# Reordered start-up: first key cast on the scalar engine, per-bias semaphores, later weight loads, and a new order for the one-time projections

A Trainium2 kernel in raw Bass, reviewed for correctness before it was run.

## The reference

~~~python
import numpy as np
import jax
import jax.numpy as jnp
def _softmax(x, axis=-1):
    return jax.nn.softmax(x, axis=axis)
def _gelu(x):
    return jax.nn.gelu(x, approximate=True)
def _silu(x):
    return jax.nn.silu(x)
def _sigmoid(x):
    return jax.nn.sigmoid(x)
def _layernorm(x, axis=-1, eps=1e-05):
    m = jnp.mean(x, axis=axis, keepdims=True)
    v = jnp.var(x, axis=axis, keepdims=True)
    return (x - m) / jnp.sqrt(v + eps)
def _scatter_add(tgt, idx, src, axis=0):
    return tgt.at[idx].add(src)
def _segment_sum(src, seg, n):
    return jax.ops.segment_sum(src, seg, n)
kernel_name = 'mk_seq_postln_d1_jaxref_r8_889007'
def setup_inputs(seed: int=0):
    np.random.seed(seed)
    _w = jnp.asarray
    def _L0_attn_setup():
        import jax, jax.numpy as jnp
        import numpy as np
        D_MODEL = 128
        N_HEADS = 16
        LAMBDA = 0.5
        EPS = 1e-09
        key = jax.random.key(seed)
        ks = jax.random.split(key, 5)
        B, L, D = (2, 256, D_MODEL)
        scale = 1.0 / np.sqrt(D)
        return {'x': jax.random.normal(ks[0], (B, L, D), dtype=jnp.float32), 'Wq': jax.random.normal(ks[1], (D, D), dtype=jnp.float32) * scale, 'bq': jnp.zeros((D,), dtype=jnp.float32), 'Wk': jax.random.normal(ks[2], (D, D), dtype=jnp.float32) * scale, 'bk': jnp.zeros((D,), dtype=jnp.float32), 'Wv': jax.random.normal(ks[3], (D, D), dtype=jnp.float32) * scale, 'bv': jnp.zeros((D,), dtype=jnp.float32), 'Wo': jax.random.normal(ks[4], (D, D), dtype=jnp.float32) * scale, 'bo': jnp.zeros((D,), dtype=jnp.float32)}
    _L0_attn_in = _L0_attn_setup()
    def _L0_ffn_setup():
        import jax, jax.numpy as jnp
        import numpy as np
        JITTER_EPS = 0.01
        def phi_routing(logits, jitter_eps=JITTER_EPS):
            m, sel = jax.lax.top_k(logits, 2)
            T, E = logits.shape
            m1 = m[:, :1]
            factor1 = jnp.maximum(jnp.abs(logits), m1)
            mask1 = (m1 - logits) / factor1 > 2.0 * jitter_eps
            p1 = jax.nn.softmax(jnp.where(mask1, -jnp.inf, logits), axis=-1)
            mult1 = jnp.take_along_axis(p1, sel[:, :1], axis=-1)
            m2 = m[:, 1:2]
            factor2 = jnp.maximum(jnp.abs(logits), m2)
            mask2 = (m2 - logits) / factor2 > 2.0 * jitter_eps
            drop_top1 = jnp.arange(E)[None, :] == sel[:, :1]
            p2 = jax.nn.softmax(jnp.where(mask2 | drop_top1, -jnp.inf, logits), axis=-1)
            mult2 = jnp.take_along_axis(p2, sel[:, 1:2], axis=-1)
            return (jnp.concatenate([mult1, mult2], axis=-1), sel)
        key = jax.random.key(seed)
        k = jax.random.split(key, 5)
        B, S, H, F, E = (1, 64, 128, 512, 8)
        return {'hidden_states': jax.random.normal(k[0], (B, S, H), jnp.float32), 'gate_w': jax.random.normal(k[1], (E, H), jnp.float32) * 0.02, 'w1': jax.random.normal(k[2], (E, F, H), jnp.float32) * 0.02, 'w2': jax.random.normal(k[3], (E, H, F), jnp.float32) * 0.02, 'w3': jax.random.normal(k[4], (E, F, H), jnp.float32) * 0.02}
    _L0_ffn_in = _L0_ffn_setup()
    _d = {'L0_attn_x': _L0_attn_in['x'], 'L0_attn_Wq': _L0_attn_in['Wq'], 'L0_attn_bq': _L0_attn_in['bq'], 'L0_attn_Wk': _L0_attn_in['Wk'], 'L0_attn_bk': _L0_attn_in['bk'], 'L0_attn_Wv': _L0_attn_in['Wv'], 'L0_attn_bv': _L0_attn_in['bv'], 'L0_attn_Wo': _L0_attn_in['Wo'], 'L0_attn_bo': _L0_attn_in['bo'], 'L0_ffn_gate_w': _L0_ffn_in['gate_w'], 'L0_ffn_w1': _L0_ffn_in['w1'], 'L0_ffn_w2': _L0_ffn_in['w2'], 'L0_ffn_w3': _L0_ffn_in['w3']}
    _x0 = _d['L0_attn_x']
    _d['L0_attn_x'] = jax.random.normal(jax.random.fold_in(jax.random.key(seed), 1), (16, 512, 128), dtype=_x0.dtype)
    del _x0
    return _d
def reference(L0_attn_x, L0_attn_Wq, L0_attn_bq, L0_attn_Wk, L0_attn_bk, L0_attn_Wv, L0_attn_bv, L0_attn_Wo, L0_attn_bo, L0_ffn_gate_w, L0_ffn_w1, L0_ffn_w2, L0_ffn_w3):
    def _L0_attn_ref(x, Wq, bq, Wk, bk, Wv, bv, Wo, bo):
        import jax, jax.numpy as jnp
        import numpy as np
        D_MODEL = 128
        N_HEADS = 16
        LAMBDA = 0.5
        EPS = 1e-09
        B, L, D = x.shape
        H = N_HEADS
        dk = D // H
        def heads(y):
            return y.reshape(B, L, H, dk).transpose(0, 2, 1, 3)
        Q = heads(x @ Wq.T + bq)
        K = heads(x @ Wk.T + bk)
        V = heads(x @ Wv.T + bv)
        scores = jnp.einsum('bhqd,bhkd->bhqk', Q, K) / jnp.sqrt(jnp.float32(dk))
        probs = jax.nn.softmax(scores, axis=-1)
        intervened = probs.at[:, :, :, 0].set(0.0)
        denom = jnp.clip(intervened.sum(axis=-1, keepdims=True), 1e-09, None)
        intervened = intervened / denom
        combined = probs + LAMBDA * (intervened - probs)
        attn_out = jnp.einsum('bhqk,bhkd->bhqd', combined, V)
        attn_out = attn_out.transpose(0, 2, 1, 3).reshape(B, L, D)
        return attn_out @ Wo.T + bo
    def _L0_ffn_ref(hidden_states, gate_w, w1, w2, w3):
        import jax, jax.numpy as jnp
        import numpy as np
        JITTER_EPS = 0.01
        def phi_routing(logits, jitter_eps=JITTER_EPS):
            m, sel = jax.lax.top_k(logits, 2)
            T, E = logits.shape
            m1 = m[:, :1]
            factor1 = jnp.maximum(jnp.abs(logits), m1)
            mask1 = (m1 - logits) / factor1 > 2.0 * jitter_eps
            p1 = jax.nn.softmax(jnp.where(mask1, -jnp.inf, logits), axis=-1)
            mult1 = jnp.take_along_axis(p1, sel[:, :1], axis=-1)
            m2 = m[:, 1:2]
            factor2 = jnp.maximum(jnp.abs(logits), m2)
            mask2 = (m2 - logits) / factor2 > 2.0 * jitter_eps
            drop_top1 = jnp.arange(E)[None, :] == sel[:, :1]
            p2 = jax.nn.softmax(jnp.where(mask2 | drop_top1, -jnp.inf, logits), axis=-1)
            mult2 = jnp.take_along_axis(p2, sel[:, 1:2], axis=-1)
            return (jnp.concatenate([mult1, mult2], axis=-1), sel)
        B, S, H = hidden_states.shape
        E = w1.shape[0]
        x = hidden_states.reshape(-1, H)
        logits = x @ gate_w.T
        routing_weights, selected = phi_routing(logits)
        T = x.shape[0]
        wte = jnp.zeros((T, E), x.dtype).at[jnp.arange(T)[:, None], selected].add(routing_weights)
        out = jnp.zeros_like(x)
        for e in range(E):
            h = jax.nn.silu(x @ w1[e].T) * (x @ w3[e].T)
            out = out + wte[:, e:e + 1] * (h @ w2[e].T)
        return out.reshape(B, S, H)
    x = L0_attn_x
    x = _layernorm(x + _L0_attn_ref(x, L0_attn_Wq, L0_attn_bq, L0_attn_Wk, L0_attn_bk, L0_attn_Wv, L0_attn_bv, L0_attn_Wo, L0_attn_bo), axis=-1)
    x = _layernorm(x + _L0_ffn_ref(x, L0_ffn_gate_w, L0_ffn_w1, L0_ffn_w2, L0_ffn_w3), axis=-1)
    return x
_drawn_inputs = setup_inputs
def setup_inputs(seed=0):
    import zlib
    import numpy as np
    out = dict(_drawn_inputs(seed))
    spreads = {'L0_attn_bq': (0.0, 0.756),
     'L0_attn_bk': (0.0, 0.8),
     'L0_attn_bv': (0.0, 0.1),
     'L0_attn_bo': (0.0, 0.1)}
    factors = {'L0_ffn_gate_w': 3.968, 'L0_ffn_w1': 3.481, 'L0_ffn_w2': 3.463, 'L0_ffn_w3': 3.464}
    for name, (base, spread) in spreads.items():
        noise = np.random.default_rng([zlib.crc32(name.encode()), seed]).standard_normal(out[name].shape)
        drawn = base * np.exp(spread * noise) if base else spread * noise
        out[name] = jnp.asarray(drawn.astype(out[name].dtype))
    for name, factor in factors.items():
        out[name] = (out[name] * factor).astype(out[name].dtype)
    return out
~~~

## The kernel before

This version passed the check below.

Parts that the change does not touch are left out, as marked.

~~~python
from contextlib import ExitStack
import numpy as np
import concourse.bass as bass
from concourse import mybir
P = 128
NB, L, D = 16, 512, 128
NH = 16
DK = D // NH
NT = NB * L
QC = L // P
HG = 4
NG = NH // HG
VW = 32
PARTS = 3
KR = PARTS * PARTS * DK
KPLANES = 2 * PARTS
MB = 3
MR = 2
E, F = 8, 512
FC = F // P
HALVES = 2
TK = HALVES * P
REGION = NT + TK
FULL = 2 * NT // TK - (E - 1)
TILES = FULL + (2 * NT - FULL * TK) // P + E - 1
ROUTED = NB - 3
FIRST = 2 * ROUTED * L // TK - (E - 1)
ROW = 132
SKIP = 1 << 20
IDLE = 24
WARMING = (16, 96)
EPS = 1e-5
JITTER2 = 0.02
SCALE = float(1.0 / np.sqrt(np.float32(DK)))
BIG = 3.0e38
def layer(nc, xT, x, wqT, wkT, wvT, woT, bq, bk, bv, bo, gateT, w1T, w3T, w2T, out):
    f32, bf16, i32 = mybir.dt.float32, mybir.dt.bfloat16, mybir.dt.int32
    ALU, ACT, AXX = mybir.AluOpType, mybir.ActivationFunctionType, mybir.AxisListType.X
    q_parts_d = nc.dram_tensor("q_parts_d", [2, PARTS, DK, NH * L], bf16).ap()
    k_parts_d = nc.dram_tensor("k_parts_d", [2, KPLANES, DK, NH * L], bf16).ap()
    y_d = nc.dram_tensor("y_d", [2 * NT, D], f32).ap()
    rows_d = nc.dram_tensor("rows_d", [E * REGION + E * TK, ROW], f32).ap()
# ... lines 43 to 46 left out
    with ctx:
        def sb(name, shape, dt=f32):
            return ctx.enter_context(nc.sbuf_tensor(name + "_sb", shape, dt))
        def sem(name):
            return ctx.enter_context(nc.semaphore(name))
        regions = [sb(f"region{n}", [P, E * F]) for n in range(4)]
        QS = [regions[n][:, :].bitcast(bf16).rearrange("p (h q) -> p h q", h=NH) for n in (0, 1)]
        KS = [regions[n][:, :].bitcast(bf16).rearrange("p (h q) -> p h q", h=NH) for n in (2, 3)]
        W1, W3, W2 = regions[0], regions[2], regions[1]
        pt_flat = [sb(f"probs{n}", [P, HG * QC * L]) for n in range(2)]
        PT = [t[:, :].rearrange("p (j c q) -> p j c q", j=HG, c=QC) for t in pt_flat]
# ... lines 58 to 72 left out
        QM, KM = ([t[:, n, :] for n in range(MB)] for t in maxima_sb)
        full = [sb(f"full_{n}", [P, L]) for n in "qk"]
        qk_parts = [sb(f"{n}_parts", [P, PARTS, L], bf16) for n in "qk"]
        VE = [sb(f"values{n}", [P, QC, NH, VW]) for n in range(2)]
# ... lines 77 to 81 left out
        TN = sb("TN", [P, NG, L // VW, VW])
# ... lines 83 to 91 left out
        LL = sb("logits", [P, 2, QC, E])
# ... lines 93 to 97 left out
        H = sb("H", [P, 2, QC, E])
# ... lines 99 to 110 left out
        XE = [sb(f"sent{n}", [P, QC, 2, ROW]) for n in range(2)]
# ... lines 112 to 125 left out
        def psum(name, banks):
            return ctx.enter_context(nc.psum_tensor(name, [P, banks, L], f32))
# ... lines 128 to 132 left out
        RING, YRING = 6, 3
        values_flat = VE[0][:, :, :, :].rearrange("p c h v -> p (c h v)")
        XG = [values_flat[:, n * HALVES * ROW:(n + 1) * HALVES * ROW].rearrange("p (w r) -> p w r", w=HALVES)
              for n in range(RING)]
        parts_flat = [t[:, :, :].rearrange("p t q -> p (t q)").bitcast(f32) for t in qk_parts]
        XGT = [parts_flat[1][:, n * TK:(n + 1) * TK] for n in range(2)]
        XB = [QM[0].bitcast(f32), QM[1].bitcast(f32),
              values_flat[:, RING * HALVES * ROW:RING * HALVES * ROW + TK], parts_flat[1][:, 2 * TK:3 * TK]]
        BRING = len(XB)
        at = 0
        SG = [carve(0, at + n * FC * TK, FC * TK).rearrange("p (c q) -> p c q", c=FC) for n in range(2)]
        at += 2 * FC * TK
        HH = [carve(0, at + n * FC * TK, FC * TK).rearrange("p (c q) -> p c q", c=FC) for n in range(2)]
        at += 2 * FC * TK
        YO = [carve(0, at + n * TK, TK).rearrange("p (w d) -> p w d", w=HALVES) for n in range(YRING)]
# ... lines 148 to 153 left out
        FRING, RRING, FSTATS = 8, 7, 4
# ... lines 155 to 157 left out
        RES = [regions[3][:, n * L:(n + 1) * L].rearrange("p (c d) -> p c d", c=QC) for n in range(RRING)]
        def statistics(at, words):
            first = RRING * L + FSTATS * QC * at
            return regions[3][:, first:first + FSTATS * QC * words]
        f_stats = statistics(0, 6).rearrange("p (n c w) -> p n c w", n=FSTATS, w=6)
        f_meanvar = statistics(6, 2).rearrange("p (n c w) -> p n c w", n=FSTATS, w=2)
        f_vareps, f_negmean, f_rstd, f_shift = (statistics(8 + n, 1).rearrange("p (n c) -> p n c", n=FSTATS)
                                                for n in range(4))
        sum_ps = [mx_ps[:, n, :] for n in range(4)] + [t[:, 0, :] for t in ring_ps]
        SUMS_HELD = len(sum_ps)
        s_weights_qk, s_weights_qk_last = sem("weights_qk"), 16 * 2
        s_biases_qk = sem("biases_qk")
        s_weights, s_weights_last = sem("weights"), 16 * 8
        s_const, s_woh = sem("constants"), sem("halved_wo")
        s_pre, s_logits, s_mags = sem("gate_sum_step"), sem("logits_done"), sem("magnitudes_done")
        s_ones = sem("rows_of_ones")
        s_pool_const, s_warm = sem("pool_constant"), sem("functions_loaded")
        s_xT, s_x = [sem(f"xT_loaded{n}") for n in range(2)], sem("x_loaded")
        s_split, s_split_step = sem("qk_split"), sem("qk_split_step")
        s_first_split, s_first_stored = sem("first_split"), [sem(f"first_{n}_stored") for n in "qk"]
        s_cleared = sem("values_and_rows_cleared")
        s_parts_stored, STORES = [sem(f"{n}_parts_stored") for n in "qk"], (16, 16 * 3)
        s_qk_loaded, UNIT_LOADS = [sem(f"qk_loaded{n}") for n in range(2 * NG)], 16 * 2
        s_maxima_in, MAXIMA_LOADS = [sem(f"maxima_operands_loaded{n}") for n in range(MB)], 16 * 2 * 2
# ... lines 182 to 207 left out
        UNITS, STEPS = NB * NG, 2 * QC
        PERIODS = range(-2, NB * NG)
        def is_unit(u):
            return 0 <= u < UNITS
        def is_seq(b):
            return 0 <= b < NB
        BEHIND = {(0, 3): ("k1", 2), (1, 3): ("v0", 1), (1, 5): ("v1", 1), (1, 7): ("px", -2),
                  (2, 5): ("wo0", -1), (2, 7): ("wo1", -1), (3, 3): ("q0", 3), (3, 5): ("q1", 3), (3, 7): ("k0", 3)}
        BEFORE = (("q0", 0), ("q1", 0), ("k0", 0), ("k1", 0))
        ONCE = {(-2, 1): ("gc", 0), (-2, 2): ("gw", 0), (-2, 3): ("v0", 0), (-2, 4): ("v1", 0), (-2, 5): ("q0", 1),
                (-2, 6): ("q1", 1), (-2, 7): ("k0", 1), (-1, 0): ("k1", 1)}
        ROUTE = {(0, 0): range(0, 3), (0, 2): range(3, 6), (0, 4): range(6, 9), (1, 0): range(9, 10), (1, 4): range(10, 13),
                 (2, 0): range(13, 16), (2, 4): range(16, 19), (3, 0): range(19, 20)}
        ring_at, ring_count = {}, 0
        for what in BEFORE:
            ring_at[what] = ring_count
            ring_count += 1
        for p in PERIODS:
            for k in range(STEPS):
                if is_unit(p):
                    ring_at["st", p, 2 * k] = ring_count
                    ring_at["st", p, 2 * k + 1] = ring_count + 1
                    ring_count += 2
                if k == 1 and is_unit(p + 1):
                    ring_at["mT", p + 1] = ring_count
                    ring_count += 1
                if (p, k) in ONCE:
# ... lines 235 to 241 left out
        TAIL_RING = {(1, 1): ("px", NB - 2), (5, 0): ("wo0", NB - 1), (5, 1): ("wo1", NB - 1),
                     (15, 1): ("px", NB - 1)}
        TAIL = ring_count
# ... lines 245 to 264 left out
        def score_keys(b, g):
            first = k_parts_d[b % 2, 1:1 + PARTS, :, HG * g * L:HG * (g + 1) * L]
            return bass.AP(first.tensor, first.offset, [[NH * L, PARTS * DK], [DK * NH * L, PARTS], [1, HG * L]])
        def maxima_rows(t, u, r):
            return t[u % MB][r:P:2, :]
        def maxima_queries(u):
            b, g = divmod(u, NG)
            first = q_parts_d[b % 2, 0:2, :, HG * g * L:HG * (g + 1) * L]
            return bass.AP(first.tensor, first.offset, [[L, HG], [NH * L, 2 * DK], [1, L]])
        def maxima_keys(u, r):
            b, g = divmod(u, NG)
            first = k_parts_d[b % 2, r:r + 2, :, HG * g * L:HG * (g + 1) * L]
            return bass.AP(first.tensor, first.offset, [[L, HG], [NH * L, 2 * DK], [1, L]])
        def split_no(b, which):
            return 2 * (b - 1) + which
        def split_done(b, which):
            return (s_first_split, 8 - which) if b == 0 else (s_split, split_no(b, which) + 1)
        def halves(t):
            return HALVES if t < FULL else 1
        def rows_in(t):
            return s_xg[t % RING], 16 * (t // RING + 1)
        def blocks_in(t):
            return s_xb_in[t % BRING], 16 * (P // VW) * (t // BRING + 1)
        def blocks(t):
            return XB[t % BRING][:, 0:P * halves(t)]
        def rows_out(t):
# ... lines 291 to 293 left out
        SPARE, SENT = 16, 16 * 2 * QC
        NORM, LN, RT, SENT_STEPS, OFFS = 8, 2 * QC, 20, QC + 3, QC + 1
        block = ctx.enter_context(nc.Block())
        @block.sync
        def _(sp):
            def load_xT(b):
                if is_seq(b - 2):
                    sp.wait_ge(s_ring_ready, ring_at["v1", b - 2] + 1)
                sp.dma_start(xT_sb[b % 2][:, :], xT[:, b * L:(b + 1) * L]).then_inc(s_xT[b % 2], 16)
            load_xT(0)
            sp.dma_start(wk_sb[:, :], wkT).then_inc(s_weights_qk, 16)
            load_xT(1)
            for dst, src in ((wvg_sb[:, 0:D], wvT), (gate_sb[:, :], gateT)):
                sp.dma_start(dst, src).then_inc(s_weights, 16)
            for j in range(HG):
                sp.dma_start(wo_sb[VW * j:VW * (j + 1), :],
                             woT.rearrange("(g j d) n -> j g d n", j=HG, d=DK)[j]).then_inc(s_weights, 16)
            sp.dma_start(bv_sb[:, :], bv.to_broadcast([P, D])).then_inc(s_weights, 16)
            sp.dma_start(bo_sb[:, :], bo.to_broadcast([P, D])).then_inc(s_weights, 16)
            def by_head(planes):
                return planes.rearrange("t d (h q) -> (d h) t q", q=L)
            def load_x(b):
                if is_seq(b - 1):
                    sp.wait_ge(s_ysum, b)
                sp.dma_start(x_sb[:, :, :], x_b[b]).then_inc(s_x, 16)
            def store_parts(b, which):
                sp.wait_ge(*split_done(b, which))
                if is_seq(b - 2):
                    for g in range(NG):
                        sp.wait_ge(*qk_loaded(NG * (b - 2) + g))
                if which == 0:
                    sp.dma_start(by_head(q_parts_d[b % 2]), qk_parts[0][:, :, :]).then_inc(s_parts_stored[0], 16)
                else:
                    for n, (i, j) in enumerate(((0, 1), (0, 2), (1, 0))):
                        parts = qk_parts[1][:, i:j + 1:j - i, :] if i < j else qk_parts[1][:, i::-1, :]
                        sp.dma_start(by_head(k_parts_d[b % 2, 2 * n:2 * n + 2]), parts).then_inc(s_parts_stored[1], 16)
            def load_maxima(u):
                b, g = divmod(u, NG)
                if g == 0:
                    for which in range(2):
                        sp.wait_ge(*(stored(b, which) if b > 0 else first_stored(which)))
                if u >= MB:
                    sp.wait_ge(s_mx_ready, QC * (u - MB + 1))
# ... lines 337 to 341 left out
            def load_qk(u):
# ... lines 343 to 346 left out
                if is_unit(u - 2 * NG):
                    sp.wait_ge(s_ring_ready, ring_at["st", u - 2 * NG, 15] + 1)
                else:
                    sp.wait_ge(s_ones, b % 2 + 1)
# ... lines 351 to 353 left out
            def move_negmax(u):
                b, g = divmod(u, NG)
                sp.wait_ge(s_m_split, u + 1)
                for t in range(MR):
                    sp.dma_start(QS[b % 2][KR + t:KR + t + 1, HG * g:HG * (g + 1), :]
                                 .rearrange("o h (c q) -> o (h c) q", c=QC),
                                 negmax_parts[u % 2][:, t, :]).then_inc(s_m_loaded[u % 2], 16)
            def load_weights(u, s_loaded, *weights):
                sp.wait_ge(s_ring_ready, ring_at["st", u, 15] + 1)
                words = slice(E * F // NG * (u % NG), E * F // NG * (u % NG + 1))
                for dst, src in weights:
                    sp.dma_start(dst[:, words], src[:, words]).then_inc(s_loaded, 16)
            sp.wait_ge(s_first_split, 3)
            sp.dma_start(by_head(q_parts_d[0, 0:2]), qk_parts[0][:, 0:2, :]).then_inc(s_first_stored[0], 16)
            sp.wait_ge(s_first_split, 4)
            sp.dma_start(by_head(k_parts_d[0, 2:3]), qk_parts[1][:, 0:1, :]).then_inc(s_first_stored[1], 16)
            sp.wait_ge(s_first_split, 6)
            sp.dma_start(by_head(k_parts_d[0, 0:2]), qk_parts[1][:, 0:2, :]).then_inc(s_first_stored[1], 16)
            load_maxima(0)
            load_maxima(1)
            sp.wait_ge(*split_done(0, 1))
            for plane in (3, 4, 5):
                sp.dma_start(by_head(k_parts_d[0, plane:plane + 1]), qk_parts[1][:, 5 - plane:6 - plane, :])\
                  .then_inc(s_parts_stored[1], 16)
            sp.wait_ge(*split_done(0, 0))
            sp.dma_start(by_head(q_parts_d[0, 2:3]), qk_parts[0][:, 2:3, :]).then_inc(s_parts_stored[0], 16)
            load_maxima(2)
            for u in (0, 1):
                load_qk(u)
# ... lines 383 to 468 left out
        def _(pe):
            def ring_bank(*what):
                n = ring_at[what]
                if n >= 3:
                    pe.wait_ge(s_ring_done, n - 2 if n < TAIL else n)
                return bank_of(n)
            def maxima(u, c):
# ... lines 476 to 494 left out
            def values(u, c):
                b, g = divmod(u, NG)
                if c == 0:
                    if u > 0:
                        pe.wait_ge(s_acc_drained, u)
                    pe.wait_ge(s_v_step, 3 * (b + 1))
                pe.wait_ge(s_ring_done, ring_at["st", u, (HG - 1) * QC + c] + 1)
                for j in range(HG):
                    last = nc.tensor.matmul(acc_ps[VW * j:VW * (j + 1), 0, :], VE[b % 2][:, c, HG * g + j, :],
# ... lines 504 to 511 left out
            def behind(name, b):
# ... lines 513 to 520 left out
                elif name == "gc":
                    pe.wait_ge(s_weights, s_weights_last)
                    pe.wait_ge(s_const, 1)
                    pe.wait_ge(s_woh, 1)
# ... lines 525 to 527 left out
                elif name == "gw":
                    pe.wait_ge(s_ring_done, ring_at["gc", b] + 1)
                    for n in range(2):
                        last = nc.tensor.matmul(bank[:, E * n:E * (n + 1)], ysum[:, n, :], wvg_sb[:, D:D + E],
# ... lines 532 to 537 left out
                elif name in ("wo0", "wo1"):
                    pe.wait_ge(s_at, b + 1)
                    if b == 0:
                        pe.wait_ge(s_ring_done, ring_at["gw", 0] + 1)
                    for i in range(QC // 2):
                        c = QC // 2 * int(name[2:]) + i
# ... lines 544 to 552 left out
            spare = ones[:, :].bitcast(bf16)
            for n in range(WARMING[0]):
                nc.tensor.matmul(acc_ps[:, 0, 0:2 * P], spare[:, 0:P], spare[:, :], start=True, stop=True)
            for what in BEFORE:
                behind(*what)
            for n in range(WARMING[1]):
                nc.tensor.matmul(acc_ps[:, 0, 0:2 * P], spare[:, 0:P], spare[:, :], start=True, stop=True)
            for p in PERIODS:
                b, g = divmod(p, NG)
                for k in range(STEPS):
                    c = k // 2
                    if k % 2 == 0 and is_unit(p + 2):
                        maxima(p + 2, c)
                        if p + 2 in (0, 1):
                            for n in range(8):
                                nc.tensor.matmul(acc_ps[:, 0, :], QM[p + 2][:, 0:P], KM[p + 2][:, :], start=True, stop=True)
                    if is_unit(p):
                        scores(p, 2 * k)
                    if k % 2 == 1 and is_unit(p - 1):
                        values(p - 1, c)
                    if p == 0:
                        for n in range(4):
                            nc.tensor.matmul(acc_ps[:, 0, 0:2 * P], ones[:, 0:P // 2].bitcast(bf16), ones[:, :].bitcast(bf16),
                                             start=True, stop=True)
# ... lines 577 to 606 left out
            def tile_down(t):
                if t == 0:
                    pe.wait_ge(s_tab_done, 1)
                    pe.wait_ge(s_ring_done, TAIL)
                if t == FIRST:
                    pe.wait_ge(s_tab_done, 3)
# ... lines 613 to 644 left out
            for b in range(NB):
                pe.wait_ge(s_f_in[b % FRING], 16 * 2 * (b // FRING + 1))
                if b >= SUMS_HELD:
                    pe.wait_ge(s_f_norm, b - SUMS_HELD + 1)
                for n, part in enumerate((Y0, Y1)):
                    last = nc.tensor.matmul(sum_ps[b % SUMS_HELD], ident[:, :], part[b % FRING].rearrange("p c d -> p (c d)"),
                                            start=(n == 0), stop=(n == 1))
                last.then_inc(s_f_sum, 1)
        @block.scalar
        def _(act):
            nc.scalar.dma_start(wq_sb[:, :], wqT).then_inc(s_weights_qk, 16)
            for dst, src in ((bq_sb, bq), (bk_sb, bk)):
                nc.scalar.dma_start(dst[:, :], src).then_inc(s_biases_qk, 16)
            act.wait_ge(s_pool_const, 1)
            nc.scalar.activation(warm[:, :], ones[:, 0:1], ACT.Identity).then_inc(s_warm, 1)
            act.wait_ge(s_biases_qk, 16 * 2)
            def ring_bank(*what):
                act.wait_ge(s_ring_ready, ring_at[what] + 1)
                return bank_of(ring_at[what])
            def exp_chunk(u, i):
                if i == 0 and u >= 2:
                    act.wait_ge(s_pv_ready, u - 1)
                nc.scalar.activation(PT[u % 2][:, i // QC, i % QC, :], ring_bank("st", u, i),
                                     ACT.Exp, scale=SCALE).then_inc(s_ring_done, 1)
            def negmax_rows(u):
                if u >= 2:
                    act.wait_ge(s_m_split, u - 1)
                nc.scalar.activation(negmax[u % 2][:, :], ring_bank("mT", u)[0:HG * QC, 0:P], ACT.Copy)\
                  .then_inc(s_ring_done, 1)
            def behind(name, b):
                if name == "gc":
                    act.wait_ge(s_weights, s_weights_last)
                    nc.scalar.activation(wog_sb[:, 0:D], wo_sb[:, :], ACT.Copy, scale=0.5).then_inc(s_woh, 1)
                bank = ring_bank(name, b)
                if name in ("q0", "q1", "k0", "k1"):
                    which = int(name[0] == "k")
                    if b > 0:
                        act.wait_ge(*split_done(b - 1, which))
                    done = nc.scalar.activation(full[which][:, half(name)], bank[:, 0:L // 2], ACT.Identity,
                                                bias=(bq_sb, bk_sb)[which][:, 0:1])
                elif name == "gc":
                    nc.scalar.activation(wvg_sb[:, D:D + E], bank[:, 0:E], ACT.Copy)
                    done = nc.scalar.activation(ysum[:, 0:2, :], bank[:, P:3 * P].rearrange("p (n d) -> p n d", n=2), ACT.Copy)
                elif name == "gw":
                    nc.scalar.activation(wog_sb[:, D:D + E], bank[:, 0:E], ACT.Copy)
                    done = nc.scalar.activation(bog_sb[:, :], bank[:, E:2 * E], ACT.Copy)
                elif name in ("v0", "v1"):
                    chunks = slice(QC // 2 * int(name[1:]), QC // 2 * (int(name[1:]) + 1))
                    if b < 2:
                        act.wait_ge(s_cleared, b + 1)
                    if b >= 2:
                        act.wait_ge(s_pv_ready, NG * (b - 1))
                    if b >= 3:
                        act.wait_ge(s_pre, 2 * (b - 2))
                    rows = bank[:, 0:QC // 2 * (D + E)].rearrange("p (c d) -> p c d", c=QC // 2)
                    nc.scalar.activation(xgate[b % 3][:, chunks, :], rows[:, :, D:D + E], ACT.Copy)
                    done = nc.scalar.activation(VE[b % 2][:, chunks, :, DK:2 * DK],
                                                rows[:, :, 0:D].rearrange("p c (h d) -> p c h d", h=NH), ACT.Copy)
                elif name in ("wo0", "wo1"):
                    chunks = slice(QC // 2 * int(name[2:]), QC // 2 * (int(name[2:]) + 1))
                    if b > 0:
                        act.wait_ge(s_ysum, b)
                        act.wait_ge(s_pre, 2 * b)
                    done = nc.scalar.activation(attn_out[:, chunks, :], bank[:, 0:QC // 2 * (D + E)]
                                                .rearrange("p (c d) -> p c d", c=QC // 2), ACT.Copy)
                elif name == "px":
                    done = nc.scalar.activation(prefix[:, :, :, :], bank[:, 0:2 * QC * E]
                                                .rearrange("p (s c e) -> p s c e", s=2, c=QC), ACT.Copy)
                done.then_inc(s_ring_done, 1)
            def magnitudes(b):
                act.wait_ge(s_logits, b + 1)
                if b > 0:
                    act.wait_ge(s_rt, RT * b)
                nc.scalar.activation(mags[:, :, :], LL[:, 0, :, :], ACT.Abs).then_inc(s_mags, 1)
            def routing_exp(b):
                act.wait_ge(s_rt, RT * b + 8)
                nc.scalar.activation(expd[:, :, :, :], dist[:, :, :, :], ACT.Exp, scale=-1.0).then_inc(s_expd, 1)
            def normed_rows(b, c):
                if c == 0:
                    act.wait_ge(s_rstd, 4 * (b + 1))
                nc.scalar.activation(XE[b % 2][:, c, 0, 0:D], ysum[:, c, :], ACT.Identity, scale=rstd[:, c:c + 1],
                                     bias=shift[:, c:c + 1]).then_inc(s_sent_step, 1)
            def copy_weights(t):
                if t >= 2:
                    act.wait_ge(s_lin, 2 * (t - 1))
                if t == FIRST:
                    act.wait_ge(s_tab_done, 3)
                expert = act.value_load(woff_i[0:1, t:t + 1], min_val=0, max_val=(E - 1) * F)
                for to, held in ((W1T, W1), (W3T, W3)):
                    nc.scalar.activation(to[t % 2], held[:, bass.ds(expert, F)], ACT.Copy, scale=2.0)\
                      .then_inc(s_w_copied, 1)
            for what in BEFORE:
                behind(*what)
            act.wait_ge(*first_stored(0))
            for r in range(2):
                nc.scalar.dma_start(maxima_rows(QM, 0, r), maxima_queries(0)).then_inc(maxima_in(0)[0], 16)
            for p in PERIODS:
                b, g = divmod(p, NG)
                for k in range(STEPS):
                    if is_unit(p):
                        exp_chunk(p, 2 * k)
                        exp_chunk(p, 2 * k + 1)
                    if k == 1 and is_unit(p + 1):
                        negmax_rows(p + 1)
                    if (p, k) in ONCE:
                        behind(*ONCE[p, k])
                    if p > -2 and (g, k) in BEHIND:
                        name, off = BEHIND[g, k]
# ... lines 753 to 760 left out
                    if (p, k) == (UNITS - 1, 5):
                        act.wait_ge(s_tab_done, 1)
                        act.wait_ge(s_w13, 16 * 2 * NG)
                        act.wait_ge(*split_done(NB - 1, 1))
                        copy_weights(0)
            for t in range(TILES):
                if is_tile(t + 1):
                    copy_weights(t + 1)
                if t == 0:
                    magnitudes(NB - 2)
                    routing_exp(NB - 2)
                act.wait_ge(s_up, t + 1)
                if t == 0:
                    act.wait_ge(s_pv_ready, UNITS - 1)
                n = P * halves(t)
                nc.scalar.activation(SG[t % 2][:, :, 0:n], up_ps[:, :, 0:n], ACT.Silu).then_inc(s_silu, 1)
# ... lines 777 to 786 left out
            for b in range(NB):
                act.wait_ge(s_f_rstd, 3 * (b + 1))
                if b >= RRING:
                    act.wait_ge(s_f_stored[b % RRING], 16 * (b // RRING))
                for c in range(QC):
                    last = nc.scalar.activation(RES[b % RRING][:, c, :], sum_ps[b % SUMS_HELD][:, P * c:P * (c + 1)],
                                                ACT.Identity, scale=f_rstd[:, b % FSTATS, c:c + 1],
                                                bias=f_shift[:, b % FSTATS, c:c + 1])
                last.then_inc(s_f_norm, 1)
        @block.vector
        def _(dve):
            V = nc.vector
            two_ones = float(np.array([0x3F803F80], np.uint32).view(np.float32)[0])
            V.memset(regions[2][64:P, :], two_ones).then_inc(s_ones, 1)
            def lead(which):
                exact, parts, n = full[which], qk_parts[which], 3 * which
                dve.wait_ge(s_ring_done, ring_at[("q1", "k1")[which], 0] + 1)
                V.tensor_copy(parts[:, 0, :], exact[:, :]).then_inc(s_first_split, 1)
                dve.wait_ge(s_first_split, n + 1)
                V.tensor_tensor(exact[:, :], exact[:, :], parts[:, 0, :], ALU.subtract).then_inc(s_first_split, 1)
                dve.wait_ge(s_first_split, n + 2)
                V.tensor_copy(parts[:, 1, :], exact[:, :]).then_inc(s_first_split, 1)
            def rest(which):
                exact, parts = full[which], qk_parts[which]
                dve.wait_ge(s_first_split, 6 + (which == 0))
                V.tensor_tensor(parts[:, 2, :], exact[:, :], parts[:, 1, :], ALU.subtract).then_inc(s_first_split, 1)
            lead(0)
            lead(1)
            rest(1)
            rest(0)
            V.memset(regions[3][64:P, :], two_ones).then_inc(s_ones, 1)
            def maxima(u, c):
                n = QC * u + c
                if c == 0 and u >= 2:
                    dve.wait_ge(s_ring_ready, ring_at["mT", u - 2] + 1)
                dve.wait_ge(s_mx_ready, n + 1)
                V.tensor_reduce(rowmax[u % 2][:, :].rearrange("p (j c) -> p j c", c=QC)[:, :, c], mx_ps[:, :, :], axis=AXX,
# ... lines 824 to 830 left out
            SUMS = TN[:, :, :, :].rearrange("p g c v -> p (g c) v")
# ... lines 832 to 839 left out
            def attn_to_rows(b):
                dve.wait_ge(s_norm, NORM * (b + 1))
                if b > 0:
                    dve.wait_ge(s_ring_ready, ring_at["wo1", b - 1] + 1)
                V.transpose(attnT[:, :], attn[:, :, :, :].rearrange("p c g d -> p (c g d)")).then_inc(s_at, 1)
            def ln_stats(b, chunks):
# ... lines 846 to 991 left out
            LAST_ROUTES = ((UNITS - 2, 4), (UNITS - 1, 0))
# ... lines 993 to 1122 left out
        def _(pool):
            G = nc.gpsimd
# ... lines 1125 to 1151 left out
            def split_negmax(u):
                pool.wait_ge(s_ring_done, ring_at["mT", u] + 1)
                if u >= 2:
                    pool.wait_ge(s_m_loaded[u % 2], 16 * MR * (u // 2))
                G.tensor_copy(negmax_parts[u % 2][:, 0, :], negmax[u % 2][:, :]).then_inc(s_m_split_step, 1)
                pool.wait_ge(s_m_split_step, u + 1)
                G.tensor_tensor(negmax_parts[u % 2][:, 1, :], negmax[u % 2][:, :], negmax_parts[u % 2][:, 0, :],
                                ALU.subtract).then_inc(s_m_split, 1)
            def split_lead(b, which):
                n = split_no(b, which)
                exact, parts = full[which], qk_parts[which]
                pool.wait_ge(s_ring_done, ring_at[("q1", "k1")[which], b] + 1)
                pool.wait_ge(*stored(b - 1, which))
                if b == 1:
                    pool.wait_ge(*first_stored(which))
                G.tensor_copy(parts[:, 0, :], exact[:, :]).then_inc(s_split_step, 1)
                pool.wait_ge(s_split_step, 3 * n + 1)
                G.tensor_tensor(exact[:, :], exact[:, :], parts[:, 0, :], ALU.subtract).then_inc(s_split_step, 1)
            def split_rest(b, which):
                n = split_no(b, which)
                exact, parts = full[which], qk_parts[which]
                pool.wait_ge(s_split_step, 3 * n + 2)
                G.tensor_copy(parts[:, 1, :], exact[:, :]).then_inc(s_split_step, 1)
                pool.wait_ge(s_split_step, 3 * n + 3)
                G.tensor_tensor(parts[:, 2, :], exact[:, :], parts[:, 1, :], ALU.subtract).then_inc(s_split, 1)
            def values_with_bias(b):
                VEb = VE[b % 2]
                pool.wait_ge(s_ring_done, ring_at["v1", b] + 1)
                if b == 0:
                    pool.wait_ge(s_weights, s_weights_last)
                G.tensor_tensor(VEb[:, :, :, 0:DK], VEb[:, :, :, DK:2 * DK],
                                bv_sb[:, :].rearrange("p (h d) -> p h d", h=NH).unsqueeze(1)
                                           .to_broadcast([P, QC, NH, DK]), ALU.add).then_inc(s_v_step, 1)
            def values_without_key0(b):
                VEb = VE[b % 2]
                pool.wait_ge(s_v_step, 3 * b + 1)
                G.tensor_scalar(VEb[:, 0, :, DK:2 * DK], VEb[:, 0, :, 0:DK], notkey0[:, 0:1], None,
                                ALU.mult).then_inc(s_v_step, 1)
                G.tensor_copy(VEb[:, 1:QC, :, DK:2 * DK], VEb[:, 1:QC, :, 0:DK]).then_inc(s_v_step, 1)
            SUMS = TN[:, :, :, :].rearrange("p g c v -> p (g c) v")
            z = SUMS[:, :, 2 * DK]
# ... lines 1193 to 1200 left out
            def normalise_second(b):
# ... lines 1202 to 1204 left out
                G.tensor_tensor(product, product, second, ALU.mult).then_inc(s_norm, 1)
                G.tensor_tensor(by_head(T2), SUMS[:, :, DK:2 * DK], per_head(2), ALU.mult).then_inc(s_norm, 1)
            def normalise_first(b):
                pool.wait_ge(s_norm, NORM * b + 6)
                G.tensor_tensor(by_head(T1), SUMS[:, :, 0:DK], per_head(0), ALU.mult).then_inc(s_norm, 1)
            def normalised_sum(b):
                pool.wait_ge(s_norm, NORM * b + 7)
# ... lines 1212 to 1215 left out
            def add_bo(b):
                pool.wait_ge(s_x, 16 * (b + 1))
                if b == 0:
                    pool.wait_ge(s_weights, s_weights_last)
                G.tensor_tensor(x_sb[:, :, :], x_sb[:, :, :],
                                bo_sb[:, :].unsqueeze(1).to_broadcast([P, QC, D]), ALU.add).then_inc(s_xb, 1)
            def residual(b):
                pool.wait_ge(s_ring_done, ring_at["wo1", b] + 1)
                if b > 0:
                    pool.wait_ge(s_logits, b)
# ... lines 1226 to 1231 left out
            def inverse_deviation(b):
# ... lines 1233 to 1240 left out
                G.tensor_tensor(pregate[:, :, :], pregate[:, :, :],
                                bog_sb[:, :].unsqueeze(1).to_broadcast([P, QC, E]), ALU.add).then_inc(s_pre, 1)
                G.tensor_tensor(rstd[:, :], rstd[:, :], minushalf[:, :], ALU.pow).then_inc(s_rstd, 1)
                pool.wait_ge(s_rstd, 4 * b + 2)
# ... lines 1245 to 1248 left out
                G.tensor_tensor(LL[:, 0, :, :], pregate[:, :, :],
                                rstd[:, :].unsqueeze(2).to_broadcast([P, QC, E]), ALU.mult).then_inc(s_logits, 1)
                G.tensor_tensor(shift[:, :], meanvar[:, :, 0], rstd[:, :], ALU.mult).then_inc(s_rstd, 1)
                pool.wait_ge(s_rstd, 4 * b + 3)
# ... lines 1253 to 1261 left out
            def count_rows(b):
                pool.wait_ge(s_ring_done, ring_at["px", b] + 1)
                if b > 0:
                    pool.wait_ge(s_rt, RT * (b - 1) + 18)
                if b == ROUTED + 1:
                    pool.wait_ge(s_tab_done, 1)
                if b > 0:
                    pool.wait_ge(s_offs, OFFS * b)
                G.tensor_copy(offs[:, 0, :], offs[:, QC, :] if b > 0 else eoff[:, :]).then_inc(s_offs, 1)
                for c in range(QC):
                    pool.wait_ge(s_offs, OFFS * b + 1 + c)
# ... lines 1273 to 1279 left out
            def store_spare_rows():
                r = E * REGION
                G.dma_start(rows_d[r:r + E * TK, :].rearrange("(e p) w -> p e w", p=P),
                            padrow[:, :].unsqueeze(1).to_broadcast([P, E * HALVES, ROW])).then_inc(s_scattered, 16)
            def clear(n):
                cst(G.memset(VE[n][:, :, :, :], 0.0))
# ... lines 1286 to 1291 left out
                    pool.wait_ge(s_mx_ready, QC * (p + 2) + w + 1)
            def chunk(n):
                return n // QC, range(n % QC, n % QC + 1)
            def scatter_chunk(b, n):
                if is_seq(b):
                    scatter(b, *chunk(n))
            pool.wait_ge(*split_done(0, 0))
            clear(0)
            clear(1)
            values_with_bias(0)
            values_without_key0(0)
            split_lead(1, 0)
            split_rest(1, 0)
            beside_reduction(-1, 1)
            split_negmax(0)
            split_lead(1, 1)
            split_rest(1, 1)
            for p in PERIODS[2:]:
                b, g = divmod(p, NG)
                if p == 2:
                    store_spare_rows()
                if g == 0:
                    beside_reduction(p, 0)
                    if is_seq(b + 2):
                        split_lead(b + 2, 0)
                    beside_reduction(p, 1)
                    if is_unit(p + 1):
# ... lines 1319 to 1423 left out
_SHAPES = {
# ... lines 1425 to 1428 left out
def kernel(**inputs):
# ... lines 1430 to 1448 left out
    args = [nc.dram_tensor(k, list(_SHAPES[k]), mybir.dt.float32, kind="ExternalInput").ap() for k in _SHAPES]
    out = nc.dram_tensor("out", [NT, D], mybir.dt.float32, kind="ExternalOutput").ap()
# ... lines 1451 to 1454 left out
~~~

## The change

The change shortens the serial start of the kernel, before the first scores can run. The scalar engine casts the leading bf16 part of sequence 0's keys while the vector engine splits the queries, and each projection waits only for its own bias. Weights not needed for the first maxima are loaded after the first maxima operands. Sequence 1's query and key projections move ahead of the gate products and sequence 0's values, with GpSimd's work reordered and the tensor engine's warming counts changed to match.

~~~diff
--- before.py
+++ after.py
@@ -27,9 +27,9 @@
 FIRST = 2 * ROUTED * L // TK - (E - 1)
 ROW = 132
 SKIP = 1 << 20
 IDLE = 24
-WARMING = (16, 96)
+WARMING = (16, 80)
 EPS = 1e-5
 JITTER2 = 0.02
 SCALE = float(1.0 / np.sqrt(np.float32(DK)))
 BIG = 3.0e38
@@ -165,9 +165,10 @@
                                                 for n in range(4))
         sum_ps = [mx_ps[:, n, :] for n in range(4)] + [t[:, 0, :] for t in ring_ps]
         SUMS_HELD = len(sum_ps)
         s_weights_qk, s_weights_qk_last = sem("weights_qk"), 16 * 2
-        s_biases_qk = sem("biases_qk")
+        s_biases_qk = [sem(f"bias_{n}") for n in "qk"]
+        s_first_cast = sem("first_keys_cast")
         s_weights, s_weights_last = sem("weights"), 16 * 8
         s_const, s_woh = sem("constants"), sem("halved_wo")
         s_pre, s_logits, s_mags = sem("gate_sum_step"), sem("logits_done"), sem("magnitudes_done")
         s_ones = sem("rows_of_ones")
@@ -213,10 +214,10 @@
             return 0 <= b < NB
         BEHIND = {(0, 3): ("k1", 2), (1, 3): ("v0", 1), (1, 5): ("v1", 1), (1, 7): ("px", -2),
                   (2, 5): ("wo0", -1), (2, 7): ("wo1", -1), (3, 3): ("q0", 3), (3, 5): ("q1", 3), (3, 7): ("k0", 3)}
         BEFORE = (("q0", 0), ("q1", 0), ("k0", 0), ("k1", 0))
-        ONCE = {(-2, 1): ("gc", 0), (-2, 2): ("gw", 0), (-2, 3): ("v0", 0), (-2, 4): ("v1", 0), (-2, 5): ("q0", 1),
-                (-2, 6): ("q1", 1), (-2, 7): ("k0", 1), (-1, 0): ("k1", 1)}
+        ONCE = {(-2, 1): ("q0", 1), (-2, 2): ("q1", 1), (-2, 3): ("k0", 1), (-2, 4): ("k1", 1), (-2, 5): ("gc", 0),
+                (-2, 6): ("gw", 0), (-2, 7): ("v0", 0), (-1, 0): ("v1", 0)}
         ROUTE = {(0, 0): range(0, 3), (0, 2): range(3, 6), (0, 4): range(6, 9), (1, 0): range(9, 10), (1, 4): range(10, 13),
                  (2, 0): range(13, 16), (2, 4): range(16, 19), (3, 0): range(19, 20)}
         ring_at, ring_count = {}, 0
         for what in BEFORE:
@@ -277,9 +278,9 @@
             return bass.AP(first.tensor, first.offset, [[L, HG], [NH * L, 2 * DK], [1, L]])
         def split_no(b, which):
             return 2 * (b - 1) + which
         def split_done(b, which):
-            return (s_first_split, 8 - which) if b == 0 else (s_split, split_no(b, which) + 1)
+            return (s_first_split, 7 - which) if b == 0 else (s_split, split_no(b, which) + 1)
         def halves(t):
             return HALVES if t < FULL else 1
         def rows_in(t):
             return s_xg[t % RING], 16 * (t // RING + 1)
@@ -302,15 +303,8 @@
                 sp.dma_start(xT_sb[b % 2][:, :], xT[:, b * L:(b + 1) * L]).then_inc(s_xT[b % 2], 16)
             load_xT(0)
             sp.dma_start(wk_sb[:, :], wkT).then_inc(s_weights_qk, 16)
             load_xT(1)
-            for dst, src in ((wvg_sb[:, 0:D], wvT), (gate_sb[:, :], gateT)):
-                sp.dma_start(dst, src).then_inc(s_weights, 16)
-            for j in range(HG):
-                sp.dma_start(wo_sb[VW * j:VW * (j + 1), :],
-                             woT.rearrange("(g j d) n -> j g d n", j=HG, d=DK)[j]).then_inc(s_weights, 16)
-            sp.dma_start(bv_sb[:, :], bv.to_broadcast([P, D])).then_inc(s_weights, 16)
-            sp.dma_start(bo_sb[:, :], bo.to_broadcast([P, D])).then_inc(s_weights, 16)
             def by_head(planes):
                 return planes.rearrange("t d (h q) -> (d h) t q", q=L)
             def load_x(b):
                 if is_seq(b - 1):
@@ -364,13 +358,20 @@
                 for dst, src in weights:
                     sp.dma_start(dst[:, words], src[:, words]).then_inc(s_loaded, 16)
             sp.wait_ge(s_first_split, 3)
             sp.dma_start(by_head(q_parts_d[0, 0:2]), qk_parts[0][:, 0:2, :]).then_inc(s_first_stored[0], 16)
-            sp.wait_ge(s_first_split, 4)
+            sp.wait_ge(s_first_cast, 1)
             sp.dma_start(by_head(k_parts_d[0, 2:3]), qk_parts[1][:, 0:1, :]).then_inc(s_first_stored[1], 16)
-            sp.wait_ge(s_first_split, 6)
+            sp.wait_ge(s_first_split, 5)
             sp.dma_start(by_head(k_parts_d[0, 0:2]), qk_parts[1][:, 0:2, :]).then_inc(s_first_stored[1], 16)
             load_maxima(0)
+            for dst, src in ((wvg_sb[:, 0:D], wvT), (gate_sb[:, :], gateT)):
+                sp.dma_start(dst, src).then_inc(s_weights, 16)
+            for j in range(HG):
+                sp.dma_start(wo_sb[VW * j:VW * (j + 1), :],
+                             woT.rearrange("(g j d) n -> j g d n", j=HG, d=DK)[j]).then_inc(s_weights, 16)
+            sp.dma_start(bv_sb[:, :], bv.to_broadcast([P, D])).then_inc(s_weights, 16)
+            sp.dma_start(bo_sb[:, :], bo.to_broadcast([P, D])).then_inc(s_weights, 16)
             load_maxima(1)
             sp.wait_ge(*split_done(0, 1))
             for plane in (3, 4, 5):
                 sp.dma_start(by_head(k_parts_d[0, plane:plane + 1]), qk_parts[1][:, 5 - plane:6 - plane, :])\
@@ -563,9 +564,9 @@
                     c = k // 2
                     if k % 2 == 0 and is_unit(p + 2):
                         maxima(p + 2, c)
                         if p + 2 in (0, 1):
-                            for n in range(8):
+                            for n in range(5 if {(p, k), (p, k + 1)} & ONCE.keys() else 8):
                                 nc.tensor.matmul(acc_ps[:, 0, :], QM[p + 2][:, 0:P], KM[p + 2][:, :], start=True, stop=True)
                     if is_unit(p):
                         scores(p, 2 * k)
                     if k % 2 == 1 and is_unit(p - 1):
@@ -652,13 +653,12 @@
                 last.then_inc(s_f_sum, 1)
         @block.scalar
         def _(act):
             nc.scalar.dma_start(wq_sb[:, :], wqT).then_inc(s_weights_qk, 16)
-            for dst, src in ((bq_sb, bq), (bk_sb, bk)):
-                nc.scalar.dma_start(dst[:, :], src).then_inc(s_biases_qk, 16)
+            for which, (dst, src) in enumerate(((bq_sb, bq), (bk_sb, bk))):
+                nc.scalar.dma_start(dst[:, :], src).then_inc(s_biases_qk[which], 16)
             act.wait_ge(s_pool_const, 1)
             nc.scalar.activation(warm[:, :], ones[:, 0:1], ACT.Identity).then_inc(s_warm, 1)
-            act.wait_ge(s_biases_qk, 16 * 2)
             def ring_bank(*what):
                 act.wait_ge(s_ring_ready, ring_at[what] + 1)
                 return bank_of(ring_at[what])
             def exp_chunk(u, i):
@@ -679,8 +679,10 @@
                 if name in ("q0", "q1", "k0", "k1"):
                     which = int(name[0] == "k")
                     if b > 0:
                         act.wait_ge(*split_done(b - 1, which))
+                    elif name[1] == "0":
+                        act.wait_ge(s_biases_qk[which], 16)
                     done = nc.scalar.activation(full[which][:, half(name)], bank[:, 0:L // 2], ACT.Identity,
                                                 bias=(bq_sb, bk_sb)[which][:, 0:1])
                 elif name == "gc":
                     nc.scalar.activation(wvg_sb[:, D:D + E], bank[:, 0:E], ACT.Copy)
@@ -734,8 +736,10 @@
                     nc.scalar.activation(to[t % 2], held[:, bass.ds(expert, F)], ACT.Copy, scale=2.0)\
                       .then_inc(s_w_copied, 1)
             for what in BEFORE:
                 behind(*what)
+            act.wait_ge(s_ring_done, ring_at["k1", 0] + 1)
+            nc.scalar.activation(qk_parts[1][:, 0, :], full[1][:, :], ACT.Copy).then_inc(s_first_cast, 1)
             act.wait_ge(*first_stored(0))
             for r in range(2):
                 nc.scalar.dma_start(maxima_rows(QM, 0, r), maxima_queries(0)).then_inc(maxima_in(0)[0], 16)
             for p in PERIODS:
@@ -798,18 +802,21 @@
             V = nc.vector
             two_ones = float(np.array([0x3F803F80], np.uint32).view(np.float32)[0])
             V.memset(regions[2][64:P, :], two_ones).then_inc(s_ones, 1)
             def lead(which):
-                exact, parts, n = full[which], qk_parts[which], 3 * which
-                dve.wait_ge(s_ring_done, ring_at[("q1", "k1")[which], 0] + 1)
-                V.tensor_copy(parts[:, 0, :], exact[:, :]).then_inc(s_first_split, 1)
-                dve.wait_ge(s_first_split, n + 1)
+                exact, parts, n = full[which], qk_parts[which], 2 * which
+                if which == 0:
+                    dve.wait_ge(s_ring_done, ring_at["q1", 0] + 1)
+                    V.tensor_copy(parts[:, 0, :], exact[:, :]).then_inc(s_first_split, 1)
+                    dve.wait_ge(s_first_split, 1)
+                else:
+                    dve.wait_ge(s_first_cast, 1)
                 V.tensor_tensor(exact[:, :], exact[:, :], parts[:, 0, :], ALU.subtract).then_inc(s_first_split, 1)
                 dve.wait_ge(s_first_split, n + 2)
                 V.tensor_copy(parts[:, 1, :], exact[:, :]).then_inc(s_first_split, 1)
             def rest(which):
                 exact, parts = full[which], qk_parts[which]
-                dve.wait_ge(s_first_split, 6 + (which == 0))
+                dve.wait_ge(s_first_split, 5 + (which == 0))
                 V.tensor_tensor(parts[:, 2, :], exact[:, :], parts[:, 1, :], ALU.subtract).then_inc(s_first_split, 1)
             lead(0)
             lead(1)
             rest(1)
@@ -1297,12 +1304,12 @@
                     scatter(b, *chunk(n))
             pool.wait_ge(*split_done(0, 0))
             clear(0)
             clear(1)
+            split_lead(1, 0)
+            split_rest(1, 0)
             values_with_bias(0)
             values_without_key0(0)
-            split_lead(1, 0)
-            split_rest(1, 0)
             beside_reduction(-1, 1)
             split_negmax(0)
             split_lead(1, 1)
             split_rest(1, 1)
~~~

## The check

The check is the build for the chip, then a run in the instruction-level simulator with its race detector on. The run must end, and the outputs must be finite and agree with the reference within bounds. The ways it can end:

A. it passes
B. a data race: two accesses to the same memory (SBUF, PSUM or DRAM) that nothing orders, a PSUM bank conflict among them
C. a semaphore race: a wait that different increments can meet, or an increment or clear that is not ordered with a wait and can change what the wait sees
D. deadlock or hang: instructions wait on each other for ever, whether the build finds the cycle, the simulator stops, or the run times out
E. NaN or inf turns up in an output or on the way
F. wrong values: finite, but they differ from the reference by more than the check allows
G. a read of memory that was never written or still holds another tile's data, or an access out of bounds
H. the build refuses the kernel: no space, an operand or instruction that the hardware rules do not allow, or a check of the builder such as low-precision accumulation
I. the chip stops the program with an error

## The review, before the run

**Split counter of sequence 0.**
- `s_first_split` is incremented only by the vector engine. `lead(0)` gives 1, 2, 3. `lead(1)` now gives 4, 5. `rest(1)` gives 6 and `rest(0)` gives 7.
- With `n = 2 * which`, the inner wait in `lead(1)` is 4, which is its own subtract. `rest` waits for 5 and then 6.
- `split_done(0, 1)` is 6 and `split_done(0, 0)` is 7. The sync engine waits for 3 for the query store and 5 for the two-part key store. All of these match.

**The new cast.**
- The scalar engine waits `s_ring_done, ring_at["k1", 0] + 1` (4), which are its own earlier evacuations, so both halves of `full[1]` have landed. It then writes `qk_parts[1][:, 0, :]`.
- The vector engine waits `s_first_cast` before it reads that part and overwrites `full[1]` in place. The sync engine waits for it before storing plane 2.
- The next scalar write of `full[1]` (`k0`, 1) waits `split_done(0, 1)`. That follows the vector chain, so it also follows the cast.
- GpSimd rewrites the part in `split_lead(1, 1)` after `stored(0, 1)`, `first_stored(1)` and its first wait on `split_done(0, 0)`.
- Shapes are `[P, L]` on both sides. The later parts are residuals of whatever the cast produced, so rounding cannot hurt.

**Biases.** Each semaphore gets one DMA of 16. `q0` and `k0` of sequence 0 wait for their own. `q1`, `k1` and later sequences follow on the same engine.

**Ring order.**
- Indices are now: sequence 0's q/k 0–3, sequence 1's q/k 4–7, `gc` 8, `gw` 9, `v0` 10, `v1` 11, `mT` 0 at 12.
- Producer and consumer both iterate `ONCE` and use `ring_at`, so bank reuse (`n - 2`) stays right.
- `gc`, `gw`, `v0`, `v1` keep their relative order. The gate columns of `wvg_sb` are therefore ready before `v0`.

**Weights.** There are still 8 DMAs, 128 counts. Visible readers (`gc` on both engines, `values_with_bias`, `add_bo`) wait `s_weights_last`. The loads sit behind `load_maxima(0)`, which needs only the first stores. Those need nothing from `gc`.

**Deadlock.**
- `load_xT(2)` now waits for `v1` at (-1, 0). Its first reader, `q0` of sequence 2, is at (-1, 3).
- `v1` needs `s_cleared`, which GpSimd gives before any new wait.
- `split_lead(1, 0)` needs `q1` of sequence 1 at (-2, 2) and the plane-2 query store. The sync engine issues that store after `load_maxima(1)`, which has no wait on the ring.
- `values_with_bias(0)` then needs `v1`. `split_negmax(0)` needs `mT` 0 at (-1, 1) and maxima (1, 1) at (-1, 2). All of these precede (-1, 3).
- The scalar engine's `q0` of sequence 2 waits `s_split` 1, which GpSimd now reaches earlier. No cycle appears.

**Least trusted place: the warming matmuls that read `QM[0]` and `KM[0]`.**
- They run at (-2, 6) after `maxima(0, 3)` has raised `s_mx_ready` to 4, the only visible wait of `load_maxima(3)`.
- Formerly `q1` and `k0` of sequence 1 were issued after these reads, so a wait on `split_done(1, 0)` also ordered them. Now that projection is at (-2, 2).
- What remains is `move_negmax(0)`, through `mT` 0 at (-1, 1), or `load_xT(2)`, through `v1` at (-1, 0). Both follow the reads.
- The sync loop is not shown. The same hazard exists for `QM[1]`, whose warming at (-1, 6) no sequence-1 projection ever covered, and that version passed. So `move_negmax(u)` very likely precedes `load_maxima(u + 3)` for every unit.

**Small points.** `set & dict.keys()` is valid Python. The reduced repetition counts carry no semaphore. `acc_ps` is restarted by the real work. Two more semaphores are allocated; 256 exist per core.

Chances: A 0.88, B 0.05, C 0.01, D 0.03, E 0.005, F 0.01, G 0.005, H 0.01, I 0.00.

Forecast: A

## The result

The version passed the check. It also gave the right result on a Trainium2 chip.

## Which parts matter

Each of these was run through the same check:

- the change without its part at lines 306 to 373 (from `for dst, src in ((wvg_sb[:, 0:D], wvT), (gate_sb[:, :], gateT)):`) of the kernel before: passed the check
- the change without its part at lines 802 to 1304 (from `exact, parts, n = full[which], qk_parts[which], 3 * which`) of the kernel before: failed with a data race ("RaceCondition: Single-core race (core 0) / WRITE(k_parts_sb) without proper synchronization with prior op WRITE(k_parts_sb) which is DVE instruction #5, but this WRITE is only synchronized with DVE instructions through #0. / Prior Instruction I-18564 : DVE TensorCopy wait:S[ring_done]>=4 out=[dt.bfloat16@k_parts_sb_set:[[1536, 128], [1, 512]]] in=[dt.float32@full_k_sb_set:[[512, 128], [1, 512]]]  update:S[first_split]++1")

## Why

The riskiest change is that key part 0 of sequence 0 gets a new writer. In the kernel before, the vector engine cast it; now the scalar engine does, with `nc.scalar.activation(qk_parts[1][:, 0, :], full[1][:, :], ACT.Copy).then_inc(s_first_cast, 1)`. This holds because the write moved and was not duplicated: the new `lead(1)` skips its `tensor_copy` and takes the branch `dve.wait_ge(s_first_cast, 1)`.

That wait orders two hazards at once. The vector engine's subtract reads part 0 and overwrites `full[1]` in place, and the cast writes the one and reads the other.

The run without lines 802 to 1304 shows what a half-made move does. There the vector engine keeps its own cast, released by the same `ring_done` value of 4 as the scalar one. The check reports "WRITE(k_parts_sb) without proper synchronization with prior op WRITE(k_parts_sb) which is DVE instruction #5, but this WRITE is only synchronized with DVE instructions through #0."

Counting `V.memset`, three instructions of `lead(0)` and the first of the old `lead(1)`, the fifth is the key cast. The message does not name the other writer's engine. The scalar cast fits, since nothing before it on that engine waits for a vector instruction.

Before the cast, `act.wait_ge(s_ring_done, ring_at["k1", 0] + 1)` is a wait for 4, the four evacuations of `BEFORE`. Both halves of `full[1]` have then landed.

Removing one increment shifts the whole `s_first_split` ladder from eight steps to seven. `lead(0)` gives 1 to 3, `lead(1)` gives 4 and 5, `rest(1)` gives 6 and `rest(0)` gives 7. `n = 2 * which`, `5 + (which == 0)` and `7 - which` all follow. Had `8 - which` stayed, `split_done(0, 0)` would ask for 8 and never be met, and the sync engine, the scalar engine and GpSimd, which all wait for it, would hang (not run). Had `n` stayed 3, `lead(1)` would wait for 5 before issuing the instruction that makes 5 (not run).

The sync engine's part is not needed for correctness: the run without lines 306 to 373 passed. With its old waits of 4 and 6, plane 2 is stored after the key subtract, which already follows the cast, and the two-part store after `rest(1)`. Both are later than necessary and still ordered. The weight loads may stand in either place, since `gc` waits `s_weights_last` on both engines.

The biases now need one semaphore each. The Trainium skill page "DMA: Bandwidth & Descriptors" says an intermediate count of a semaphore shared by DMAs in flight does not tell what has landed. A wait for 16 on the old shared `s_biases_qk` would therefore not have proved that `bq` was present (not run).

The `ONCE` reorder stays consistent because the index build and the scalar engine's loop both go through `ONCE` and `ring_at`. GpSimd's order follows it: `split_lead(1, 0)` needs ring index 5, `values_with_bias(0)` index 11. Between them GpSimd waits for nothing that depends on its own later work.

The evidence leaves two things open. What keeps the warming reads of `QM[0]` and `KM[0]` ahead of their reload lies in lines left out; the pass shows only that no race was reported. The `ONCE` order, the GpSimd order and the warming counts were not run apart.

## On a chip

This version also gave the right result on a Trainium2 chip, so for its values little is left open beyond that result. Whether the start became faster, and whether 80 warming matmuls and groups of five keep the array at its full clock, is shown by no run here; the Trainium skill page "TensorE: Matmul & The Clock Gate" ties the clock to recent activity, which the check does not judge.

## The review in hindsight

The forecast was right. The step that decided it is the section on the new cast, "The vector engine waits `s_first_cast` before it reads that part and overwrites `full[1]` in place", together with the recount of `s_first_split` to 7. The failed run without the vector and GpSimd part shows that this is one place where the change could have broken.

The review did not say outright that the vector engine's own cast of key part 0 is gone, and that is the fact the failed run turns on. It is implied by its count of 4 and 5 for `lead(1)`.

It put its least trust in the warming reads of `QM[0]` and `KM[0]`. The pass agrees with its inference, but the ordering it supposed, that `move_negmax(u)` precedes `load_maxima(u + 3)`, lies in lines left out and was not tested on its own. Its remark that the weight loads' new place is harmless fits the run in which they stayed in the old place, which passed too.

## What to carry to other kernels

When one step of a chain moves to another engine, check that the old engine's write is removed, and that it waits for the new writer before it reads the result or overwrites the source. The run that kept both writers failed with a write-against-write race. Then, on the counter that lost an increment, renumber every wait whose count included it: the old sync waits, which became later than needed, still passed in the run that kept them, but a wait above the counter's new last value, or for an increment that its own engine has yet to issue, would hang (not run). Two DMAs in flight together that are to be waited for separately need a semaphore each.
